# Rework of the last FFN token tile and the expert-combine tail: processing order, work split, residual-tile homes and semaphore counts

A Trainium2 kernel in raw Bass, reviewed for correctness before it was run.

## The reference

~~~python
import numpy as np
import jax
import jax.numpy as jnp
def _softmax(x, axis=-1):
    return jax.nn.softmax(x, axis=axis)
def _gelu(x):
    return jax.nn.gelu(x, approximate=True)
def _silu(x):
    return jax.nn.silu(x)
def _sigmoid(x):
    return jax.nn.sigmoid(x)
def _layernorm(x, axis=-1, eps=1e-05):
    m = jnp.mean(x, axis=axis, keepdims=True)
    v = jnp.var(x, axis=axis, keepdims=True)
    return (x - m) / jnp.sqrt(v + eps)
def _scatter_add(tgt, idx, src, axis=0):
    return tgt.at[idx].add(src)
def _segment_sum(src, seg, n):
    return jax.ops.segment_sum(src, seg, n)
kernel_name = 'mk_gnn_ffn_d1_gnn_r8_ff7541'
def setup_inputs(seed: int=0):
    np.random.seed(seed)
    _w = jnp.asarray
    def _rec_inputs():
        import jax
        import jax.numpy as jnp
        _gk = jax.random.key(seed)
        x = -8.776e-05 + 1 * jax.random.normal(jax.random.fold_in(_gk, 1), (1250, 512), jnp.float32)
        _s = jax.random.randint(jax.random.fold_in(_gk, 2), (20000,), 0, 1250, jnp.int32)
        _d = jax.random.randint(jax.random.fold_in(_gk, 3), (20000,), 0, 1250, jnp.int32)
        _loop = jnp.arange(1250, dtype=jnp.int32)
        src = jnp.concatenate([_s, _d, _loop])
        dst = jnp.concatenate([_d, _s, _loop])
        _o = jnp.argsort(dst, stable=True)
        src = src[_o]
        dst = dst[_o]
        return (x, src, dst)
    x, src, dst = _rec_inputs()
    def _L0_gnn_setup():
        import jax, jax.numpy as jnp
        import numpy as np
        N, E, D = (1250, 20000, 512)
        def _graph_conv_max(x, src, dst, W_rel, b, W_root):
            agg = jax.ops.segment_max(x[src], dst, num_segments=N)
            agg = jnp.where(jnp.isfinite(agg), agg, 0.0)
            return agg @ W_rel.T + b + x @ W_root.T
        key = jax.random.key(seed)
        ks = jax.random.split(key, 8)
        x = jax.random.normal(ks[0], (N, D), dtype=jnp.float32)
        edge_index = jax.random.randint(ks[1], (2, E), 0, N, dtype=jnp.int64)
        s = 1.0 / np.sqrt(D)
        W1_rel = jax.random.uniform(ks[2], (D, D), jnp.float32, -s, s)
        b1 = jax.random.uniform(ks[3], (D,), jnp.float32, -s, s)
        W1_root = jax.random.uniform(ks[4], (D, D), jnp.float32, -s, s)
        W2_rel = jax.random.uniform(ks[5], (D, D), jnp.float32, -s, s)
        b2 = jax.random.uniform(ks[6], (D,), jnp.float32, -s, s)
        W2_root = jax.random.uniform(ks[7], (D, D), jnp.float32, -s, s)
        return {'x': x, 'edge_index': edge_index, 'W1_rel': W1_rel, 'b1': b1, 'W1_root': W1_root, 'W2_rel': W2_rel, 'b2': b2, 'W2_root': W2_root}
    _L0_gnn_all = _L0_gnn_setup()
    _L0_gnn_in = {k: v for k, v in _L0_gnn_all.items() if k in ('W1_rel', 'b1', 'W1_root', 'W2_rel', 'b2', 'W2_root')}
    del _L0_gnn_all
    def _L0_ffn_setup():
        import jax, jax.numpy as jnp
        import numpy as np
        B, T, D = (4, 1024, 512)
        E, F, CAP = (8, 256, 512)
        key = jax.random.key(seed)
        ks = jax.random.split(key, 6)
        s = 0.02
        return {'x': jax.random.normal(ks[0], (B, T, D), dtype=jnp.float32), 'Wr': jax.random.normal(ks[1], (D, E), dtype=jnp.float32) * s, 'W1': jax.random.normal(ks[2], (E, D, F), dtype=jnp.float32) * s, 'b1': jax.random.normal(ks[3], (E, F), dtype=jnp.float32) * s, 'W2': jax.random.normal(ks[4], (E, F, D), dtype=jnp.float32) * s, 'b2': jax.random.normal(ks[5], (E, D), dtype=jnp.float32) * s}
    _L0_ffn_all = _L0_ffn_setup()
    _L0_ffn_in = {k: v for k, v in _L0_ffn_all.items() if k in ('Wr', 'W1', 'b1', 'W2', 'b2')}
    del _L0_ffn_all
    return {'x': x, 'src': src, 'dst': dst, 'L0_gnn_W1_rel': _L0_gnn_in['W1_rel'], 'L0_gnn_b1': _L0_gnn_in['b1'], 'L0_gnn_W1_root': _L0_gnn_in['W1_root'], 'L0_gnn_W2_rel': _L0_gnn_in['W2_rel'], 'L0_gnn_b2': _L0_gnn_in['b2'], 'L0_gnn_W2_root': _L0_gnn_in['W2_root'], 'L0_ffn_Wr': _L0_ffn_in['Wr'], 'L0_ffn_W1': _L0_ffn_in['W1'], 'L0_ffn_b1': _L0_ffn_in['b1'], 'L0_ffn_W2': _L0_ffn_in['W2'], 'L0_ffn_b2': _L0_ffn_in['b2']}
def reference(x, src, dst, L0_gnn_W1_rel, L0_gnn_b1, L0_gnn_W1_root, L0_gnn_W2_rel, L0_gnn_b2, L0_gnn_W2_root, L0_ffn_Wr, L0_ffn_W1, L0_ffn_b1, L0_ffn_W2, L0_ffn_b2):
    import jax
    import jax.numpy as jnp
    def _L0_gnn_ref(x, edge_index, W1_rel, b1, W1_root, W2_rel, b2, W2_root):
        import jax, jax.numpy as jnp
        import numpy as np
        N, E, D = (1250, 20000, 512)
        def _graph_conv_max(x, src, dst, W_rel, b, W_root):
            agg = jax.ops.segment_max(x[src], dst, num_segments=N)
            agg = jnp.where(jnp.isfinite(agg), agg, 0.0)
            return agg @ W_rel.T + b + x @ W_root.T
        src, dst = (edge_index[0], edge_index[1])
        h = jax.nn.relu(_graph_conv_max(x, src, dst, W1_rel, b1, W1_root))
        h = jax.nn.relu(_graph_conv_max(h, src, dst, W2_rel, b2, W2_root))
        return h
    def _L0_ffn_ref(x, Wr, W1, b1, W2, b2):
        import jax, jax.numpy as jnp
        import numpy as np
        B, T, D = (4, 1024, 512)
        E, F, CAP = (8, 256, 512)
        Bb, Tt, Dd = x.shape
        N = Bb * Tt
        C = min(CAP, N)
        x_flat = x.reshape(N, Dd)
        logits = x_flat @ Wr
        probs = jax.nn.softmax(logits, axis=0)
        vals, idx = jax.lax.top_k(probs.T, C)
        selected = x_flat[idx]
        h = jax.nn.gelu(jnp.einsum('ecd,edf->ecf', selected, W1) + b1[:, None, :], approximate=False)
        out_e = jnp.einsum('ecf,efd->ecd', h, W2) + b2[:, None, :]
        weighted = vals[..., None] * out_e
        output = jnp.zeros_like(x_flat).at[idx.reshape(-1)].add(weighted.reshape(-1, Dd))
        return output.reshape(Bb, Tt, Dd)
    edge_index = jnp.stack([src, dst])
    x = x + _L0_gnn_ref(_layernorm(x, axis=-1), edge_index, L0_gnn_W1_rel, L0_gnn_b1, L0_gnn_W1_root, L0_gnn_W2_rel, L0_gnn_b2, L0_gnn_W2_root)
    x = x + _L0_ffn_ref(_layernorm(x, axis=-1)[None], L0_ffn_Wr, L0_ffn_W1, L0_ffn_b1, L0_ffn_W2, L0_ffn_b2)[0]
    return x
_drawn_inputs = setup_inputs
def setup_inputs(seed=0):
    import zlib
    import numpy as np
    out = dict(_drawn_inputs(seed))
    spreads = {}
    factors = {'L0_gnn_b1': 6.703,
     'L0_gnn_b2': 3.95,
     'L0_ffn_Wr': 8.0,
     'L0_ffn_W1': 8.0,
     'L0_ffn_b1': 64.0,
     'L0_ffn_W2': 8.0,
     'L0_ffn_b2': 64.0}
    for name, (base, spread) in spreads.items():
        noise = np.random.default_rng([zlib.crc32(name.encode()), seed]).standard_normal(out[name].shape)
        drawn = base * np.exp(spread * noise) if base else spread * noise
        out[name] = jnp.asarray(drawn.astype(out[name].dtype))
    for name, factor in factors.items():
        out[name] = (out[name] * factor).astype(out[name].dtype)
    return out
~~~

## The kernel before

This version passed the check below.

Parts that the change does not touch are left out, as marked.

~~~python
import concourse.bass as bass
from concourse import mybir
from contextlib import ExitStack
F32, I32, BF16 = mybir.dt.float32, mybir.dt.int32, mybir.dt.bfloat16
ALU, ACT, AX = mybir.AluOpType, mybir.ActivationFunctionType, mybir.AxisListType
P = 128
N, E, D = 1250, 41250, 512
C = D // P
NX, F = 8, 256
FC = F // P
CAP = 512
NQ = -(-N // P)
NS = NQ * P
LIGHT = N - (NQ - 1) * P
SHADOW = P - LIGHT
DROWS = 125
DLEN = E // DROWS
SLOTS = 12
MAXR = 64
UNROLL = 4
AHEAD = 10
PEELED = 3 * UNROLL
MINR = PEELED + UNROLL + 1
RUN = MAXR + SLOTS + 4
ZERO = N
TROWS = N + 1 + P
BIG = 3.4028235e38
EPS = 1e-5
GROUP = 2
SUBS = SLOTS // GROUP
NW = NX // 2
LATE = 6
NPE, NDV = 3, 3
NAC = NX - NPE - NDV
SPANS = ((0, LIGHT), (P, NS))
SHIFTS = (28, 24, 20, 16, 12, 8, 4, 0)
NEWTON = 3
RSQRT = 4 + 2 * NEWTON
J = P // NX
NC = 10
CN = N // NC
KP = 2
TC = NC * KP
PAIRS = TC // 2
LCAP = 40
LW = MAXR + 8
LPAD = LCAP + 16
FIXED = 5
MINP = 2 * (FIXED + 1)
NEG = -3e38
PARTS = ((0, 112), (112, CN))
# ... lines 52 to 62 left out
def build(nc, x, src, dst, w1_rel, b1, w1_root, w2_rel, b2, w2_root, wr, fw1, fb1, fw2, fb2, out):
    with ExitStack() as ctx:
        def sb(name, shape, dt=F32):
            return ctx.enter_context(nc.sbuf_tensor(name, shape, dt))
        def ps(name, shape, dt=F32):
            return ctx.enter_context(nc.psum_tensor(name, shape, dt))
        def sem(name):
            return ctx.enter_context(nc.semaphore(name))
        def dram(name, shape, dt=F32):
            return nc.dram_tensor(name, shape, dt, kind="Internal").ap()
# ... lines 73 to 92 left out
        HID = NX * FC * P
# ... lines 94 to 118 left out
        LT = sb("LT", [P, NS])
# ... lines 120 to 122 left out
        big_x = big[:, 0:NQ * D].rearrange("p (q d) -> p q d", q=NQ)
        big_rows = big[:, NQ * D:NQ * D + NQ * DLEN].rearrange("p (q d) -> p q d", q=NQ)
        big_w = big[:, 0:4 * C * D].rearrange("p (w c d) -> p w c d", w=4, c=C)
        big_xs = big[:, 0:NQ * 2 * D].rearrange("p (q a d) -> p q a d", q=NQ, a=2)
        big_xs2 = big[:, 0:NQ * 2 * D].rearrange("p (q k) -> p q k", q=NQ)
        ystage = big[:, 4 * D:(4 + NX) * D].rearrange("p (e d) -> p e d", e=NX)
        ahead = big[:, 14 * D:18 * D].rearrange("p (a u d) -> p a u d", a=2, u=2)
        xload, rload = ahead[:, 0, :, :], ahead[:, 1, :, :]
        yt = big[:, D:3 * D].rearrange("p (u d) -> p u d", u=2)
        x2all = big[:, 10 * D:20 * D].rearrange("p (q d) -> p q d", q=NQ)
        dg = mem[:, 0:2 * NPE * P].rearrange("p (u e m) -> p u e m", u=2, e=NPE)
        wT = mem[0:NX, 2 * NPE * P:2 * NPE * P + NS]
        prob, above = (hst[:, i * NQ * NX:(i + 1) * NQ * NX].rearrange("p (q e) -> p q e", e=NX) for i in range(2))
        cuts = hst[:, 2 * NQ * NX:2 * NQ * NX + 2 * NX].rearrange("p (a e) -> p a e", a=2)
        one_of = ident[:, 0:P:J]
        scaled = [mem[:, i:i + 2 * D].rearrange("p (u d) -> p u d", u=2) for i in (HID, HID + 6 * D)]
        row_t, row_j, row_y = (mem[:, HID + i * 3 * D:HID + i * 3 * D + NS] for i in range(3))
        wraw = weights[:, 8 * C * D:12 * C * D].rearrange("p (w c d) -> p w c d", w=4, c=C)
        dstA, dstB = LT[0:DROWS, 0:DLEN].bitcast(I32), LT[0:DROWS, DLEN:2 * DLEN]
        brow = acc[0:1, :, :]
        bias3, ones3 = sb("bias3", [3, 2, D], BF16), sb("ones3", [3, P], BF16)
        bparts = [m[0:1, 0:D].bitcast(BF16).rearrange("p (l d) -> p l d", l=2) for m in
                  (xin, rootT[:, :, :].rearrange("p c m -> p (c m)"), x2t)]
        wrs, wrx = sb("wrs", [P, C, NX]), sb("wrx", [P, C, NX, J])
        b1r = sb("b1r", [NX * FC, P])
# ... lines 148 to 198 left out
        th, Tv, ti = sb("th", [P, 1], I32), sb("Tv", [P, 1], I32), sb("ti", [P, 1], I32)
        thf, Cv = sb("thf", [P, 1]), sb("Cv", [P, 1])
        cn = sb("cn", [P, 1])
        wtok = sb("wtok", [P, NQ, NX])
        prow = ps("prow", [P, 3 * 512])
        pt0, pt1, pg = (prow[:, 512 * i:512 * i + 512] for i in range(3))
        pp = [ps("pp0", [P, 2, 512]), ps("pp1", [P, 2, 512])]
        ph, po = ([pp[i][:, u, :] for u in range(2)] for i in range(2))
        pl = ps("pl", [P, 512])
        names = """x dst small dnx gt gfree gedge gmax edge general w fw tab tab2 x2m src dstf rec recs xs xsd
            ready done init fin rin rT rTe aT aTe gn h sc xl x2 x2s xn nT nTe lg lge hb ge hx hxe b1 h2 hT hTe rp r2
            ob oe fb2 gd bn rc hs nmx exp apart_s warm apart_g apart_v x2l y out
            neg bits bias pairs pa ga merge""".split()
        S = {n: sem("s_" + n) for n in names}
        s_gather = [sem(f"s_gather{j}") for j in range(SLOTS)]
        s_ic = [sem(f"s_ic{h}") for h in range(SUBS)]
        s_od = [sem(f"s_od{u}") for u in range(2)]
        s_sel, s_hot = ([sem(f"{n}{u}") for u in range(2)] for n in ("s_sel", "s_hot"))
        s_rows = [sem(f"s_rows{q}") for q in range(NQ)]
# ... lines 218 to 223 left out
        def after(eng, chain, n):
            eng.wait_ge(chain.sem, n)
        s.dma_start(dstA[:, :], dst.rearrange("(r l) -> r l", r=DROWS)).then_inc(S["dst"], 16)
        a.dma_start(dnexti[0:DROWS - 1, :], dst.rearrange("(r l) -> r l", r=DROWS)[1:DROWS, 0:2]).then_inc(S["dnx"], 16)
        a.dma_start(srcp[0:1, 0:E], src.rearrange("(a n) -> a n", a=1)).then_inc(S["src"], 16)
        a.dma_start(brow[0:1, 0, :], b1.rearrange("(a n) -> a n", a=1)).then_inc(S["small"], 16)
        a.dma_start(brow[0:1, 1, :], b2.rearrange("(a n) -> a n", a=1)).then_inc(S["small"], 16)
        a.dma_start(wrs[:, :, :], wr.rearrange("(c p) e -> p c e", p=P)).then_inc(S["small"], 16)
        a.dma_start(b1r[:, :], fb1.rearrange("e (f p) -> (e f) p", p=P)).then_inc(S["small"], 16)
        def rsqrt_steps(res, var, ve, tmp):
            yield v.tensor_scalar(ve[:, :], var, EPS, None, ALU.add)
# ... lines 235 to 272 left out
        for tab in (tab1, tab2):
            for i in range(2):
                a.dma_start(tab[ZERO:ZERO + 1, i, :], zrow[:, :]).then_inc(S["tab"], 16)
        a.dma_start(srcp[0:1, E:E + RUN], zrow[:, 0:RUN].bitcast(I32)).then_inc(S["src"], 16)
        a.dma_start(rootd[0, 0:1, :], zrow[:, 0:D]).then_inc(S["hs"], 16)
        after(a, cg, n_neg)
# ... lines 279 to 286 left out
        n_nident = ca.do(a.activation(nident[:, :], ident[:, :], ACT.Copy, scale=-1.0))
        v.wait_ge(S["dst"], 16)
        n_dstB = cv.link(v.tensor_copy(dstB[:, :], dstA[:, :]))
        after(s, cv, n_dstB)
        s.dma_start(dstf, dstB[:, :]).then_inc(S["dstf"], 16)
        cv.link(v.memset(dnext[:, :], float(N)))
        v.wait_ge(S["dnx"], 16)
        cv.link(v.tensor_copy(dnext[0:DROWS - 1, :], dnexti[0:DROWS - 1, 0:1]))
        cv.do(v.tensor_tensor(uns[:, 0:1], dstB[:, DLEN - 1:DLEN], dnext[0:DROWS, :], ALU.is_gt))
        cv.do(v.scalar_tensor_tensor(junk[0:DROWS, NS - DLEN:NS - 1], dstB[:, 0:DLEN - 1], 0.0, dstB[:, 1:DLEN],
                                     ALU.add, ALU.is_gt, accum_out=uns[:, 1:2]))
        HQ = NQ // 2
        xc = x.rearrange("(c p) d -> p c d", p=CN)
        for lo, hi in PARTS:
            s.dma_start(big_x[lo:hi, 0:HQ, :], xc[lo:hi, 0:HQ, :]).then_inc(S["x"], 16)
        s.wait_ge(s_rows[NQ - 1], 16)
        for lo, hi in PARTS:
            s.dma_start(big_x[lo:hi, HQ:NQ, :], xc[lo:hi, HQ:NQ, :]).then_inc(S["x"], 16)
        s.dma_start(tab1[0:N, 0, :], x).then_inc(S["tab"], 16)
        for i, w in enumerate((w1_rel, w1_root, w2_rel, w2_root)):
            s.dma_start(wraw[:, i, :, :], w.rearrange("(c p) i -> p c i", p=P)).then_inc(S["w"], 16)
# ... lines 308 to 320 left out
        after(g, cv, n_rowi)
        g.wait_ge(S["dstf"], 16)
        for q in range(NQ):
            if q == NQ - 1:
                g.wait_ge(S["small"], 64)
            g.indirect_dma_start(big_rows[:, q, :], None, dstf,
                                 bass.IndirectOffsetOnAxis(rowi[:, q:q + 1], 0)).then_inc(s_rows[q], 16)
        cg.do(g.memset(ones3[:, :], 1.0))
        cg.link(g.tensor_copy(bparts[0], brow))
# ... lines 330 to 379 left out
        for q in range(NQ):
# ... lines 381 to 389 left out
            g.indirect_dma_start(recd, bass.IndirectOffsetOnAxis(ranki[0:m, q:q + 1], 0), rec[0:m, q, :],
                                 None).then_inc(S["rec"], 16)
        v.wait_ge(S["x"], 64)
        cv.link(v.memset(mv[:, :, :], 1.0))
# ... lines 394 to 401 left out
        n_mean = cv.do(v.scalar_tensor_tensor(nmean[:, :], mv[:, :, 0], -1.0, rstd[:, :], ALU.mult, ALU.mult))
        s.wait_ge(S["rec"], 16 * NQ)
        s.dma_start(recs[0:LIGHT, 0, :], recd[0:LIGHT, :]).then_inc(S["recs"], 16)
        s.dma_start(recs[LIGHT:P, 0, :], recd[N - SHADOW:N, :]).then_inc(S["recs"], 16)
        s.dma_start(recs[:, 1:NQ, :], recd[LIGHT:N, :].rearrange("(q p) c -> p q c", p=P)).then_inc(S["recs"], 16)
        s.dma_start(k0i[:, :], recd[N - SHADOW - 1:N - SHADOW, 2:3].to_broadcast([P, 1])).then_inc(S["recs"], 16)
        after(a, cg, n_neg)
        after(a, cv, n_mean)
# ... lines 410 to 413 left out
        for lo, hi in PARTS:
            s.dma_start(tab1[0:N, 1, :].rearrange("(c p) d -> p c d", p=CN)[lo:hi], big_x[lo:hi, :, :])\
                .then_inc(S["tab"], 16)
        after(a, ca, n_norm)
        n_high = [ca.do(a.activation(hot[0:CN, c, 0, :], big_x[0:CN, c, :], ACT.Copy)) for c in range(NC)]
# ... lines 419 to 423 left out
        for i, wt in enumerate((wrel[0], wroot[0], wrel[1], wroot[1])):
            for k in range(C):
# ... lines 426 to 431 left out
                evs.append(ca.do(a.activation(wt[:, k, :], b[:, :], ACT.Copy)))
        t.wait_ge(S["small"], 64)
        after(t, ca, n_row)
        a.wait_ge(S["small"], 64)
        n_wrx = ca.do(a.activation(wrx[:, :, :, :], wrs[:, :, :].unsqueeze(3).to_broadcast([P, C, NX, J]), ACT.Copy))
        n_wraw = ct.n
# ... lines 438 to 458 left out
        for c in range(NC):
            low(c)
            if c + 2 < NC:
                middle(c + 2)
        v.wait_ge(S["recs"], 64)
        cv.do(v.tensor_copy(k0[:, :], k0i[:, :]))
        cv.do(v.tensor_copy(sdeg[:, :], recs[:, :, 2]))
# ... lines 466 to 477 left out
        after(g, cv, n)
        g.wait_ge(S["src"], 32)
        for q in range(NQ):
            g.indirect_dma_start(runs[:, q, :], None, srcp,
                                 bass.IndirectOffsetOnAxis(starti[:, q:q + 1], 1)).then_inc(s_run[q], 16)
        cv.do(v.memset(cap[:, 0:NQ - 1], -BIG))
        cv.link(v.tensor_scalar(k0s[:, :], shm[:, :], 2.0, -1.0, ALU.mult, ALU.add))
# ... lines 485 to 667 left out
        for l in range(2):
# ... lines 669 to 734 left out
            with s.Fori(0, 1):
                s.sem_inc(S["apart_s"], 1)
            g.wait_ge(S["general"], l + 1)
            table = (tab1, tab2)[l].rearrange("n a d -> (n a) d")
            if l == 0:
                after(g, ca, n_idx1)
            else:
                g.wait_ge(S["xsd"], 16 * NQ)
                g.wait_ge(S["tab2"], 16 * NQ)
                g.wait_ge(S["x2s"], 16)
            if l == 0:
                r1g = g.value_load(meta1[0:1, NQ:NQ + 1], min_val=NQ * MINP // 2, max_val=NQ * LCAP // 2)
# ... lines 747 to 750 left out
            def gathers(i, h):
# ... lines 752 to 756 left out
                for j in range(h * GROUP, (h + 1) * GROUP):
                    g.indirect_dma_start(rings[l][:, j, :], None, table,
                                         bass.IndirectOffsetOnAxis(ic[:, j:j + 1], 0)).then_inc(s_gather[j], 16)
            with g.Fori(0, n_groups // SUBS) as i:
                for h in range(SUBS):
# ... lines 762 to 775 left out
            with v.If(good_v == 0):
                if l == 0:
                    v.wait_ge(S["bits"], 32)
                    after(v, ca, n_idxf)
                v.wait_ge(S["gt"], 32 * l + 16)
                v.memset(maxima, -BIG).then_inc(S["gmax"], 1)
                v.wait_ge(S["gmax"], 3 * l + 1)
                v.sem_inc(S["gfree"], 1)
                with v.Fori(0, DROWS) as r:
                    v.wait_ge(S["gedge"], r * 32 + (DROWS * 32 * l + 32))
                    v.sem_inc(S["apart_v"], 1)
                    with v.Fori(0, DLEN) as e:
# ... lines 788 to 790 left out
                        v.tensor_tensor(col, col, rows[:, bass.ds(vs, 1), :].rearrange("p n j -> p (n j)"), ALU.max)\
                            .then_inc(S["edge"], 1)
                        v.wait_ge(S["edge"], 1)
                        v.sem_clear(S["edge"])
                    v.sem_inc(S["gfree"], 1)
                v.tensor_scalar(rows, maxima, -BIG, None, ALU.is_gt).then_inc(S["gmax"], 1)
                v.wait_ge(S["gmax"], 3 * l + 2)
                v.tensor_tensor(maxima, maxima, rows, ALU.mult).then_inc(S["gmax"], 1)
                v.wait_ge(S["gmax"], 3 * l + 3)
            r8v = v.value_load(meta1[0:1, NQ:NQ + 1], min_val=NQ * MINP // 2, max_val=NQ * LCAP // 2) * 2 if l else 0
            def pe_pair(q, j):
# ... lines 802 to 807 left out
            def pool_pair(r, first=None):
# ... lines 809 to 814 left out
                else:
                    v.scalar_tensor_tensor(accg, carry[:, :].unsqueeze(1).to_broadcast([P, 2, D]), first, pair,
                                           ALU.min, ALU.max).then_inc(S["done"], 2)
            def vec_tile_1(q, u):
                first, last = isinstance(q, int) and q == 0, isinstance(q, int) and q == NQ - 1
# ... lines 820 to 855 left out
                if first:
                    v.wait_ge(S["fin"], 1)
                    cv.link(v.tensor_copy(carry[:, :], agg[:, :]))
            def one_round(r, side=0, alternating=True):
                v.wait_ge(S["ready"], r8v + r + 1)
                v.wait_ge(S["done"], r8v + r + (SLOTS - 1 if alternating else SLOTS))
                v.tensor_tensor(acc[:, side, :], acc[:, side, :], rings[l][:, bass.ds(r % SLOTS, 1), :].rearrange("p a d -> p (a d)"),
                                ALU.max).then_inc(S["done"], 1)
# ... lines 864 to 869 left out
            def add_and_moments(q):
# ... lines 871 to 876 left out
                v.wait_ge(S["xl"], (q + 1) * 32)
                v.wait_ge(S["x2s"], q * 16 + 16)
                v.tensor_tensor(hst[:, :], pg, rl, ALU.add).then_inc(S["h2"], 1)
                v.wait_ge(S["h2"], q + 1)
                v.scalar_tensor_tensor(x2t[:, :], hst[:, :], 0.0, xl, ALU.max, ALU.add).then_inc(S["x2"], 1)
                v.wait_ge(S["x2"], q + 1)
                v.bn_stats(st2[:, :], x2t[:, :]).then_inc(S["bn"], 1)
                v.wait_ge(S["bn"], 2 * q + 1)
                v.sem_inc(S["apart_v"], 1)
# ... lines 886 to 896 left out
            def vec_tile(q):
# ... lines 898 to 905 left out
                col = cap[:, q:q + 1]
                v.tensor_scalar(acc[:, 0, :], carry[:, :], col, None, ALU.min).then_inc(S["init"], 1)
                v.tensor_scalar(acc[:, 1, :], carry[:, :], col, None, ALU.min).then_inc(S["init"], 1)
                v.wait_ge(S["init"], 3 * q + 2)
                v.sem_inc(S["apart_v"], 1)
# ... lines 911 to 926 left out
                v.wait_ge(S["gd"], q + 1)
                v.scalar_tensor_tensor(agg[:, :], acc[:, 0, :], BIG, agg[:, :], ALU.min, ALU.mult).then_inc(S["fin"], 1)
                v.wait_ge(S["fin"], k + q + 1)
                if first:
# ... lines 931 to 975 left out
            def root_product(q, cs):
# ... lines 977 to 979 left out
                for c in cs:
                    t.matmul(pg, rootT[:, c, :], wroot[0][:, c, :], start=False, stop=False)
            def neighbours(q):
                t.wait_ge(S["fin"], l * NQ + (q + 1))
                four(pt1, agg, "aT")
            def neighbours_product(q, cs=range(C)):
                k = l * NQ
                if cs[0] == 0:
# ... lines 988 to 996 left out
                four(pt1, hst, "hT")
            def next_root_product(q, cs):
                if cs[0] == 0:
                    t.wait_ge(S["hTe"], q + 1)
                    t.matmul(pl[:, :], ones3[:, :], bias3[:, 1, :], start=True, stop=False)
                for c in cs:
                    ins = t.matmul(pl[:, :], xnT[:, c, :], wroot[1][:, c, :], start=False, stop=c == C - 1)
                if cs[-1] == C - 1:
                    ins.then_inc(S["rp"], 1)
            def ffn(q, between):
                t.wait_ge(S["xn"], q + 1)
                four(pt0, xin, "nT")
                t.wait_ge(S["nTe"], q + 1)
                for c in range(C):
                    ins = t.matmul(pl[:, 0:P], wrx[:, c, :, :].rearrange("p e j -> p (e j)"), xnT[:, c, :],
                                   start=c == 0, stop=c == C - 1)
                ins.then_inc(S["lg"], 1)
                def up(w):
                    if w >= 2:
# ... lines 1016 to 1026 left out
                def down(w):
                    t.wait_ge(S["hxe"], q * NW + (w + 1))
                    for e in range(2 * w, 2 * w + 2):
                        if e >= 2:
                            t.wait_ge(S["oe"], q * NX + (e - 1))
                        for f in range(FC):
                            ins = t.matmul(po[e % 2][:, :], hT[:, e * FC + f, :], w2s[:, e, f, :],
# ... lines 1034 to 1036 left out
                up(1)
                flip(0)
                up(2)
                down(0)
                flip(1)
                up(3)
                flip(2)
                down(1)
                flip(3)
                between()
                down(2)
                down(3)
            if l == 0:
                def pairs(q, u, js):
                    for j in js:
                        if j == 0:
                            t.wait_ge(s_hot[u], q // 2 * 2 + 2)
                        if j > 1 or not isinstance(q, int) or q:
                            t.wait_ge(S["pa"], q * PAIRS + (j - 1))
                        for k in range(KP):
                            for w in range(3):
# ... lines 1058 to 1088 left out
            else:
                t.wait_ge(S["fw"], 32 * NX + 16)
                def neighbours_product_0():
                    t.wait_ge(S["fin"], NQ + 1)
                    four(pt1, agg, "aT")
                    t.wait_ge(S["aTe"], NQ + 1)
                    for c in range(C):
                        ins = t.matmul(pg, aggT[:, c, :], wrel[1][:, c, :], start=c == 0, stop=c == C - 1)
                    ins.then_inc(S["gn"], 1)
                neighbours_product_0()
                for q in range(NQ - 2):
                    ffn(q, lambda: (neighbours(q + 1), neighbours_product(q + 1)))
                ffn(NQ - 2, lambda: None)
                neighbours(NQ - 1)
                neighbours_product(NQ - 1)
                ffn(NQ - 1, lambda: None)
            def background(q):
                a.dma_start(xsd[bass.ds(q, 1), :, :].rearrange("a p d -> (a p) d"),
                            big_xs[:, bass.ds(q, 1), 0, :].rearrange("p a d -> p (a d)")).then_inc(S["xsd"], 16)
                a.dma_start(tab2[bass.ds(q * (N // NQ), N // NQ), 0, :], x[bass.ds(q * (N // NQ), N // NQ), :])\
                    .then_inc(S["tab2"], 16)
            def next_selectors(q, u):
                a.wait_ge(S["pairs"], q * PAIRS + PAIRS)
                a.dma_start(sel[u].rearrange("p k m -> p (k m)"), ttd[bass.ds(q + 2, 1), :].to_broadcast([P, TC * P]))\
                    .then_inc(s_sel[u], 16)
            def expert_weights(e):
                a.dma_start(w2s[:, bass.ds(e, 1), :, :].rearrange("p a c f -> p (a c) f"),
                            fw2[bass.ds(e, 1), :, :].rearrange("a (c p) f -> p (a c) f", p=P)).then_inc(S["fw"], 16)
            def own_rows(q):
                a.activation(xin[:, :], big_xs[:, bass.ds(q, 1), 1, :].rearrange("p a d -> p (a d)"), ACT.Copy)\
                    .then_inc(S["rin"], 1)
                a.wait_ge(S["rT"], q + 1)
                a.activation(rootT[:, :, :].rearrange("p c m -> p (c m)"), pt0, ACT.Copy).then_inc(S["rTe"], 1)
            def act_tile_1(q, u=None, expert=False, last=False):
                a.wait_ge(S["aT"], q + 1)
                a.activation(aggT[:, :, :].rearrange("p c m -> p (c m)"), pt1, ACT.Copy).then_inc(S["aTe"], 1)
                if u is not None:
                    one_hot(q + 2, u)
# ... lines 1127 to 1130 left out
                a.wait_ge(S["hT"], q + 1)
                a.activation(xnT[:, :, :].rearrange("p c m -> p (c m)"), pt1, ACT.Copy).then_inc(S["hTe"], 1)
                background(q)
                if expert:
                    expert_weights(q)
                a.wait_ge(S["rp"], q + 1)
                a.wait_ge(S["hs"], 16 * q + 16)
                a.activation(x2t[:, :], pl[:, :], ACT.Copy).then_inc(S["r2"], 1)
                a.wait_ge(S["r2"], q + 1)
                a.dma_start(rootd[bass.ds(q, 1), :, :].rearrange("a p d -> (a p) d"), x2t[:, :]).then_inc(S["hs"], 16)
                if not last:
                    own_rows(q + 1)
            def load_ahead(q):
                for m, d in ((xload, xsd), (rload, rootd)):
                    if isinstance(q, int):
                        a.dma_start(m[:, q % 2, :], d[q, :, :]).then_inc(S["xl"], 16)
                    else:
                        a.dma_start(m[:, bass.ds(q % 2, 1), :].rearrange("p u d -> p (u d)"),
                                    d[bass.ds(q, 1), :, :].rearrange("a p d -> (a p) d")).then_inc(S["xl"], 16)
            def evacuate_agg(q):
                a.wait_ge(S["aT"], NQ + q + 1)
                a.activation(aggT[:, :, :].rearrange("p c m -> p (c m)"), pt1, ACT.Copy).then_inc(S["aTe"], 1)
            def act_tile_2(q):
                last = isinstance(q, int) and q == NQ - 1
                a.activation(warm[:, 0:1], shm[:, :], ACT.Gelu).then_inc(S["warm"], 1)
                a.wait_ge(S["nT"], q + 1)
                a.activation(xnT[:, :, :].rearrange("p c m -> p (c m)"), pt0, ACT.Copy).then_inc(S["nTe"], 1)
                if last:
                    a.activation(warm[:, 1:2], shm[:, :], ACT.Exp).then_inc(S["warm"], 1)
                a.wait_ge(S["lg"], q + 1)
                a.activation(LT[:, bass.ds(q * P, P)], pl[:, 0:P], ACT.Copy).then_inc(S["lge"], 1)
                if last:
                    a.wait_ge(S["nmx"], 2)
# ... lines 1164 to 1170 left out
                    a.wait_ge(S["hx"], q * NW + (w + 1))
                    a.activation(hT[:, 4 * w:4 * w + 4, :].rearrange("p c m -> p (c m)"), pt0, ACT.Copy)\
                        .then_inc(S["hxe"], 1)
                def downs(w):
                    if w % 2 == 0:
                        a.wait_ge(s_od[w // 2], q * 16)
                    for e in range(2 * w, 2 * w + 2):
                        a.wait_ge(S["ob"], q * NX + (e + 1))
                        a.activation(ystage[:, e, :], po[e % 2][:, :], ACT.Copy).then_inc(S["oe"], 1)
                    if w % 2:
                        a.wait_ge(S["oe"], q * NX + (2 * w + 2))
                        e = 2 * w - 2
                        a.dma_start(yd[bass.ds(q, 1), :, e:e + 4, :].rearrange("a p e d -> (a p) (e d)"),
                                    ystage[:, e:e + 4, :].rearrange("p e d -> p (e d)")).then_inc(s_od[w // 2], 16)
                gelus(0)
                gelus(1)
                flipped(0)
                gelus(2)
                downs(0)
                flipped(1)
                a.wait_ge(S["x2"], q + 1)
                a.dma_start(x2d[bass.ds(q, 1), :, :].rearrange("a p d -> (a p) d"), x2t[:, :])\
                    .then_inc(S["x2s"], 16)
                if not last:
                    load_ahead(q + 1)
                gelus(3)
                flipped(2)
                downs(1)
                flipped(3)
                if q < NQ - 2:
                    evacuate_agg(q + 1)
                downs(2)
                downs(3)
            if l == 0:
                a.dma_start(tab2[N + 1:TROWS, :, :].rearrange("n a d -> (n a) d"), x[0:2 * P, :])\
                    .then_inc(S["x2s"], 16)
                after(a, ct, n_wraw)
                a.wait_ge(S["general"], 1)
                own_rows(0)
                for q in range(NQ):
                    if q + 2 < NQ:
                        next_selectors(q, q % 2)
                    act_tile_1(q, q % 2 if q + 2 < NQ else None, expert=q < NX - 1, last=q == NQ - 1)
            else:
                load_ahead(0)
                evacuate_agg(0)
                for q in range(NQ - 2):
                    act_tile_2(q)
                act_tile_2(NQ - 2)
                evacuate_agg(NQ - 1)
                act_tile_2(NQ - 1)
        v.wait_ge(S["lge"], NQ)
        cv.link(v.tensor_reduce(mxl[:, 2:3], LT[:, NS - P:], AX.X, ALU.max))
        cv.link(v.tensor_reduce(mxl[:, 0:1], mxl[:, :], AX.X, ALU.max))
        v.tensor_scalar(nmx[:, :], mxl[:, 0:1], -1.0, None, ALU.mult).then_inc(S["nmx"], 1)
        v.tensor_scalar(row_y, LT[:, :], -1.0, mxl[:, 0:1], ALU.mult, ALU.add).then_inc(S["nmx"], 1)
        v.wait_ge(S["nmx"], 2)
        cv.link(v.memset(row_y[:, LIGHT:P], BIG))
        def digits(row, thr, op):
            cv.link(v.tensor_scalar(row_t, row, thr, None, op, ALU.add, accum_out=cn[:, :]))
# ... lines 1231 to 1274 left out
        after(v, ca, n_above)
        cv.link(v.tensor_tensor(above, above, pg[:, 0:NX].unsqueeze(1).to_broadcast([P, NQ, NX]), ALU.is_ge))
        n = cv.do(v.tensor_tensor(wtok[:, :, :], above, prob, ALU.mult))
        after(a, cv, n)
        after(v, cv, n)
        after(t, cv, n)
        flat = [ph[0], ph[1], pl]
        for q in range(NQ):
            n_flat = ct.do(t.transpose(flat[q // 4][0:NX, q % 4 * P:q % 4 * P + P], wtok[:, q, :], ident[:, :]))
        UQ = NQ // 2
        def load(q):
            s.dma_start(late[:, q % LATE, :, :].rearrange("p e d -> p (e d)"),
                        yd[q, :, :, :].rearrange("p e d -> p (e d)")).then_inc(s_yl[q % LATE], 16)
        s.wait_ge(S["fin"], 2 * NQ)
        s.wait_ge(S["gn"], 2 * NQ)
        for u in range(2):
            s.wait_ge(s_od[u], 16 * (NQ - 1))
        load(0)
        s.wait_ge(S["xn"], NQ)
        s.wait_ge(S["x2s"], 16 * NQ + 16)
        for q in range(NQ - 2):
            s.dma_start(x2all[:, NQ - 1 - q, :], x2d[q, :, :]).then_inc(S["x2l"], 16)
        s.wait_ge(S["hx"], NQ * NW)
        load(2)
        load(3)
        after(s, cv, n_rowj)
        load(1)
        for u in range(2):
            s.wait_ge(s_od[u], 16 * NQ)
        for q in (NQ - 2, NQ - 1):
            s.dma_start(x2all[:, NQ - 1 - q, :], x2d[q, :, :]).then_inc(S["x2m"], 16)
        s.wait_ge(S["ob"], NQ * NX)
        load(4)
        load(5)
        s.wait_ge(S["x2l"], 16 * (NQ - 2))
        s.wait_ge(S["x2m"], 32)
        def loaded(q):
            s.wait_ge(s_yl[q % LATE], 16 * (q // LATE + 1))
            s.sem_inc(S["y"], 1)
        for q in range(LATE):
            loaded(q)
        for q in range(LATE, NQ):
            s.wait_ge(s_yv[(q - LATE) % 2], (q - LATE) // 2 + 2)
            load(q)
        for q in range(LATE, NQ):
            loaded(q)
        for i in range(UQ):
            for u in range(2):
                q = i * 2 + u
                a.wait_ge(s_free[u], i + 1)
                for e in range(NPE):
                    a.activation(dg[:, u, e, :], ident[:, :], ACT.Copy,
                                 scale=wtok[:, bass.ds(q, 1), e].rearrange("p a -> p a")).then_inc(s_dg[u], 1)
                if q == 0:
                    after(a, ct, n_flat)
                    for k, m in enumerate(flat):
                        hi = min(4 * P, NS - 4 * P * k)
                        n_wT = ca.do(a.activation(wT[:, 4 * P * k:4 * P * k + hi], m[0:NX, 0:hi], ACT.Copy))
                a.wait_ge(S["y"], q + 1)
                a.wait_ge(s_ya[u], i * NAC + NAC)
                for k in range(NAC):
                    a.activation(scaled[k][:, u, :], late[:, bass.ds(i % (LATE // 2) * 2 + u, 1), NPE + NDV + k, :].rearrange("p a d -> p (a d)"),
                                 ACT.Copy, scale=wtok[:, bass.ds(q, 1), NPE + NDV + k].rearrange("p a -> p a")).then_inc(s_ys[u], 1)
        t.wait_ge(S["fb2"], 16)
        for u in range(2):
            t.wait_ge(s_od[u], 16 * NQ)
        for u in range(2):
            t.sem_inc(s_free[u], 1)
        for i in range(UQ):
            for u in range(2):
                t.wait_ge(s_dg[u], NPE * i + NPE)
                t.wait_ge(S["y"], i * 2 + (u + 1))
                t.wait_ge(s_yv[u], i + 1)
                for e in range(NPE):
                    t.matmul(po[u][:, :], dg[:, u, e, :], late[:, bass.ds(i % (LATE // 2) * 2 + u, 1), e, :].rearrange("p a d -> p (a d)"),
                                   start=e == 0, stop=False)
                after(t, ca, n_wT)
                t.matmul(po[u][:, :], wT[:, (i * 2 + u) * P:(i * 2 + u) * P + P], b2x[:, :], start=False, stop=True)\
                    .then_inc(s_free[u], 1)
        for u in range(2):
            v.sem_inc(s_yv[u], 1)
            g.sem_inc(s_ya[u], NAC)
        for i in range(UQ):
            for u in range(2):
                q = i * 2 + u
                v.wait_ge(S["y"], i * 2 + (u + 1))
                v.wait_ge(s_ya[u], i * NAC + 2 * NAC)
                for e in range(NPE, NPE + NDV):
                    v.scalar_tensor_tensor(
                        yt[:, u, :], late[:, bass.ds(i % (LATE // 2) * 2 + u, 1), e, :].rearrange("p a d -> p (a d)"),
                        wtok[:, bass.ds(q, 1), e],
                        yt[:, u, :] if e > NPE else
                        x2all[:, bass.ds((NQ - 1 - u) - i * 2, 1), :].rearrange("p a d -> p (a d)"),
                        ALU.mult, ALU.add).then_inc(s_yc[u], 1)
                    v.wait_ge(s_yc[u], NDV * i + (e - NPE + 1))
                v.wait_ge(s_free[u], i + 2)
                v.sem_inc(S["apart_v"], 1)
                v.tensor_tensor(x2all[:, bass.ds((NQ - 1 - u) - i * 2, 1), :].rearrange("p a d -> p (a d)"),
                                yt[:, u, :], po[u][:, :], ALU.add).then_inc(s_yv[u], 1)
        g.wait_ge(S["x2l"], 16 * (NQ - 2))
        g.wait_ge(S["x2m"], 32)
        def share(q):
            for k in range(NAC):
                g.wait_ge(s_ys[q % 2], q // 2 * NAC + k + 1)
                if k:
                    g.wait_ge(s_ya[q % 2], q // 2 * NAC + NAC + k)
                g.tensor_tensor(x2all[:, NQ - 1 - q, :], x2all[:, NQ - 1 - q, :], scaled[k][:, q % 2, :], ALU.add)\
                    .then_inc(s_ya[q % 2], 1)
        share(0)
        share(1)
        for q in range(NQ):
            m = P if q else LIGHT
            if q + 2 < NQ:
                share(q + 2)
            g.wait_ge(s_yv[q % 2], q // 2 + 2)
            g.indirect_dma_start(out, bass.IndirectOffsetOnAxis(nodei[0:m, q:q + 1], 0),
                                 x2all[0:m, NQ - 1 - q, :], None).then_inc(S["out"], 16)
        g.wait_ge(S["out"], 16 * NQ)
NAMES = ["x", "src", "dst", "L0_gnn_W1_rel", "L0_gnn_b1", "L0_gnn_W1_root", "L0_gnn_W2_rel", "L0_gnn_b2",
         "L0_gnn_W2_root", "L0_ffn_Wr", "L0_ffn_W1", "L0_ffn_b1", "L0_ffn_W2", "L0_ffn_b2"]
def kernel(**inputs):
    import numpy as np
    import concourse.bacc as bacc
    from concourse.bass_utils import run_bass_kernel_spmd
    nc = bacc.Bacc("TRN2", target_bir_lowering=False, num_devices=1)
    arrays, args = {}, []
    for name in NAMES:
        a = np.ascontiguousarray(inputs[name])
        arrays[f"in_{name}"] = a
        args.append(nc.dram_tensor(f"in_{name}", a.shape, mybir.dt.from_np(a.dtype), kind="ExternalInput").ap())
    out = nc.dram_tensor("out_0", (N, D), F32, kind="ExternalOutput").ap()
# ... lines 1406 to 1408 left out
~~~

## The change

The last token tile's expert outputs stay in `ystage`, and its residual stays in `x2t`, instead of going through DRAM and back. The combine loop then takes tile 9 seventh, after six tiles already in `late`, so the reloads of tiles 6, 7 and 8 are hidden behind it. One expert moves from the Scalar/Pool pair to Vector (`NDV` 4, `NAC` 1). The last neighbour product moves into the middle of `ffn(NQ - 2)`, so tile 9's normalisation can start sooner.

~~~diff
--- before.py
+++ after.py
@@ -29,10 +29,11 @@
 GROUP = 2
 SUBS = SLOTS // GROUP
 NW = NX // 2
 LATE = 6
-NPE, NDV = 3, 3
+NPE, NDV = 3, 4
 NAC = NX - NPE - NDV
+ORDER = tuple(range(6)) + (NQ - 1,) + tuple(range(6, NQ - 1))
 SPANS = ((0, LIGHT), (P, NS))
 SHIFTS = (28, 24, 20, 16, 12, 8, 4, 0)
 NEWTON = 3
 RSQRT = 4 + 2 * NEWTON
@@ -128,15 +129,15 @@
         ystage = big[:, 4 * D:(4 + NX) * D].rearrange("p (e d) -> p e d", e=NX)
         ahead = big[:, 14 * D:18 * D].rearrange("p (a u d) -> p a u d", a=2, u=2)
         xload, rload = ahead[:, 0, :, :], ahead[:, 1, :, :]
         yt = big[:, D:3 * D].rearrange("p (u d) -> p u d", u=2)
-        x2all = big[:, 10 * D:20 * D].rearrange("p (q d) -> p q d", q=NQ)
+        x2home = [big[:, (19 - q) * D:(20 - q) * D] for q in range(NQ - 2)] + [big[:, 3 * D:4 * D], x2t[:, :]]
         dg = mem[:, 0:2 * NPE * P].rearrange("p (u e m) -> p u e m", u=2, e=NPE)
         wT = mem[0:NX, 2 * NPE * P:2 * NPE * P + NS]
         prob, above = (hst[:, i * NQ * NX:(i + 1) * NQ * NX].rearrange("p (q e) -> p q e", e=NX) for i in range(2))
         cuts = hst[:, 2 * NQ * NX:2 * NQ * NX + 2 * NX].rearrange("p (a e) -> p a e", a=2)
         one_of = ident[:, 0:P:J]
-        scaled = [mem[:, i:i + 2 * D].rearrange("p (u d) -> p u d", u=2) for i in (HID, HID + 6 * D)]
+        scaled = [mem[:, HID:HID + 2 * D].rearrange("p (u d) -> p u d", u=2)]
         row_t, row_j, row_y = (mem[:, HID + i * 3 * D:HID + i * 3 * D + NS] for i in range(3))
         wraw = weights[:, 8 * C * D:12 * C * D].rearrange("p (w c d) -> p w c d", w=4, c=C)
         dstA, dstB = LT[0:DROWS, 0:DLEN].bitcast(I32), LT[0:DROWS, DLEN:2 * DLEN]
         brow = acc[0:1, :, :]
@@ -204,9 +205,9 @@
         pt0, pt1, pg = (prow[:, 512 * i:512 * i + 512] for i in range(3))
         pp = [ps("pp0", [P, 2, 512]), ps("pp1", [P, 2, 512])]
         ph, po = ([pp[i][:, u, :] for u in range(2)] for i in range(2))
         pl = ps("pl", [P, 512])
-        names = """x dst small dnx gt gfree gedge gmax edge general w fw tab tab2 x2m src dstf rec recs xs xsd
+        names = """x dst small dnx gt gfree gedge gmax edge general w fw tab tab2 src dstf rec recs xs xsd
             ready done init fin rin rT rTe aT aTe gn h sc xl x2 x2s xn nT nTe lg lge hb ge hx hxe b1 h2 hT hTe rp r2
             ob oe fb2 gd bn rc hs nmx exp apart_s warm apart_g apart_v x2l y out
             neg bits bias pairs pa ga merge""".split()
         S = {n: sem("s_" + n) for n in names}
@@ -1002,9 +1003,9 @@
                 for c in cs:
                     ins = t.matmul(pl[:, :], xnT[:, c, :], wroot[1][:, c, :], start=False, stop=c == C - 1)
                 if cs[-1] == C - 1:
                     ins.then_inc(S["rp"], 1)
-            def ffn(q, between):
+            def ffn(q, between=None, amid=None):
                 t.wait_ge(S["xn"], q + 1)
                 four(pt0, xin, "nT")
                 t.wait_ge(S["nTe"], q + 1)
                 for c in range(C):
@@ -1042,10 +1043,13 @@
                 up(3)
                 flip(2)
                 down(1)
                 flip(3)
-                between()
+                if between:
+                    between()
                 down(2)
+                if amid:
+                    amid()
                 down(3)
             if l == 0:
                 def pairs(q, u, js):
                     for j in js:
@@ -1096,13 +1100,11 @@
                         ins = t.matmul(pg, aggT[:, c, :], wrel[1][:, c, :], start=c == 0, stop=c == C - 1)
                     ins.then_inc(S["gn"], 1)
                 neighbours_product_0()
                 for q in range(NQ - 2):
-                    ffn(q, lambda: (neighbours(q + 1), neighbours_product(q + 1)))
-                ffn(NQ - 2, lambda: None)
-                neighbours(NQ - 1)
-                neighbours_product(NQ - 1)
-                ffn(NQ - 1, lambda: None)
+                    ffn(q, between=lambda: (neighbours(q + 1), neighbours_product(q + 1)))
+                ffn(NQ - 2, amid=lambda: (neighbours(NQ - 1), neighbours_product(NQ - 1)))
+                ffn(NQ - 1)
             def background(q):
                 a.dma_start(xsd[bass.ds(q, 1), :, :].rearrange("a p d -> (a p) d"),
                             big_xs[:, bass.ds(q, 1), 0, :].rearrange("p a d -> p (a d)")).then_inc(S["xsd"], 16)
                 a.dma_start(tab2[bass.ds(q * (N // NQ), N // NQ), 0, :], x[bass.ds(q * (N // NQ), N // NQ), :])\
@@ -1176,9 +1178,9 @@
                         a.wait_ge(s_od[w // 2], q * 16)
                     for e in range(2 * w, 2 * w + 2):
                         a.wait_ge(S["ob"], q * NX + (e + 1))
                         a.activation(ystage[:, e, :], po[e % 2][:, :], ACT.Copy).then_inc(S["oe"], 1)
-                    if w % 2:
+                    if w % 2 and not last:
                         a.wait_ge(S["oe"], q * NX + (2 * w + 2))
                         e = 2 * w - 2
                         a.dma_start(yd[bass.ds(q, 1), :, e:e + 4, :].rearrange("a p e d -> (a p) (e d)"),
                                     ystage[:, e:e + 4, :].rearrange("p e d -> p (e d)")).then_inc(s_od[w // 2], 16)
@@ -1187,20 +1189,22 @@
                 flipped(0)
                 gelus(2)
                 downs(0)
                 flipped(1)
-                a.wait_ge(S["x2"], q + 1)
-                a.dma_start(x2d[bass.ds(q, 1), :, :].rearrange("a p d -> (a p) d"), x2t[:, :])\
-                    .then_inc(S["x2s"], 16)
                 if not last:
+                    a.wait_ge(S["x2"], q + 1)
+                    a.dma_start(x2d[bass.ds(q, 1), :, :].rearrange("a p d -> (a p) d"), x2t[:, :])\
+                        .then_inc(S["x2s"], 16)
                     load_ahead(q + 1)
                 gelus(3)
                 flipped(2)
                 downs(1)
                 flipped(3)
                 if q < NQ - 2:
                     evacuate_agg(q + 1)
                 downs(2)
+                if q == NQ - 2:
+                    evacuate_agg(q + 1)
                 downs(3)
             if l == 0:
                 a.dma_start(tab2[N + 1:TROWS, :, :].rearrange("n a d -> (n a) d"), x[0:2 * P, :])\
                     .then_inc(S["x2s"], 16)
@@ -1213,13 +1217,10 @@
                     act_tile_1(q, q % 2 if q + 2 < NQ else None, expert=q < NX - 1, last=q == NQ - 1)
             else:
                 load_ahead(0)
                 evacuate_agg(0)
-                for q in range(NQ - 2):
+                for q in range(NQ):
                     act_tile_2(q)
-                act_tile_2(NQ - 2)
-                evacuate_agg(NQ - 1)
-                act_tile_2(NQ - 1)
         v.wait_ge(S["lge"], NQ)
         cv.link(v.tensor_reduce(mxl[:, 2:3], LT[:, NS - P:], AX.X, ALU.max))
         cv.link(v.tensor_reduce(mxl[:, 0:1], mxl[:, :], AX.X, ALU.max))
         v.tensor_scalar(nmx[:, :], mxl[:, 0:1], -1.0, None, ALU.mult).then_inc(S["nmx"], 1)
@@ -1280,116 +1281,107 @@
         after(t, cv, n)
         flat = [ph[0], ph[1], pl]
         for q in range(NQ):
             n_flat = ct.do(t.transpose(flat[q // 4][0:NX, q % 4 * P:q % 4 * P + P], wtok[:, q, :], ident[:, :]))
-        UQ = NQ // 2
         def load(q):
             s.dma_start(late[:, q % LATE, :, :].rearrange("p e d -> p (e d)"),
                         yd[q, :, :, :].rearrange("p e d -> p (e d)")).then_inc(s_yl[q % LATE], 16)
         s.wait_ge(S["fin"], 2 * NQ)
         s.wait_ge(S["gn"], 2 * NQ)
         for u in range(2):
-            s.wait_ge(s_od[u], 16 * (NQ - 1))
+            s.wait_ge(s_od[u], 16 * (NQ - 2))
         load(0)
         s.wait_ge(S["xn"], NQ)
-        s.wait_ge(S["x2s"], 16 * NQ + 16)
-        for q in range(NQ - 2):
-            s.dma_start(x2all[:, NQ - 1 - q, :], x2d[q, :, :]).then_inc(S["x2l"], 16)
+        s.wait_ge(S["x2s"], 16 * NQ)
+        for q in range(NQ - 1):
+            s.dma_start(x2home[q], x2d[q, :, :]).then_inc(S["x2l"], 16)
         s.wait_ge(S["hx"], NQ * NW)
         load(2)
         load(3)
         after(s, cv, n_rowj)
         load(1)
-        for u in range(2):
-            s.wait_ge(s_od[u], 16 * NQ)
-        for q in (NQ - 2, NQ - 1):
-            s.dma_start(x2all[:, NQ - 1 - q, :], x2d[q, :, :]).then_inc(S["x2m"], 16)
         s.wait_ge(S["ob"], NQ * NX)
         load(4)
         load(5)
-        s.wait_ge(S["x2l"], 16 * (NQ - 2))
-        s.wait_ge(S["x2m"], 32)
-        def loaded(q):
-            s.wait_ge(s_yl[q % LATE], 16 * (q // LATE + 1))
+        s.wait_ge(S["x2l"], 16 * (NQ - 1))
+        for u in range(2):
+            s.wait_ge(s_od[u], 16 * (NQ - 1))
+        def loaded(p):
+            q = ORDER[p]
+            if q == NQ - 1:
+                s.wait_ge(S["oe"], NQ * NX)
+            else:
+                s.wait_ge(s_yl[q % LATE], 16 * (q // LATE + 1))
             s.sem_inc(S["y"], 1)
-        for q in range(LATE):
-            loaded(q)
-        for q in range(LATE, NQ):
+        for p in range(LATE + 1):
+            loaded(p)
+        for q in range(LATE, NQ - 1):
             s.wait_ge(s_yv[(q - LATE) % 2], (q - LATE) // 2 + 2)
             load(q)
-        for q in range(LATE, NQ):
-            loaded(q)
-        for i in range(UQ):
-            for u in range(2):
-                q = i * 2 + u
-                a.wait_ge(s_free[u], i + 1)
-                for e in range(NPE):
-                    a.activation(dg[:, u, e, :], ident[:, :], ACT.Copy,
-                                 scale=wtok[:, bass.ds(q, 1), e].rearrange("p a -> p a")).then_inc(s_dg[u], 1)
-                if q == 0:
-                    after(a, ct, n_flat)
-                    for k, m in enumerate(flat):
-                        hi = min(4 * P, NS - 4 * P * k)
-                        n_wT = ca.do(a.activation(wT[:, 4 * P * k:4 * P * k + hi], m[0:NX, 0:hi], ACT.Copy))
-                a.wait_ge(S["y"], q + 1)
-                a.wait_ge(s_ya[u], i * NAC + NAC)
-                for k in range(NAC):
-                    a.activation(scaled[k][:, u, :], late[:, bass.ds(i % (LATE // 2) * 2 + u, 1), NPE + NDV + k, :].rearrange("p a d -> p (a d)"),
-                                 ACT.Copy, scale=wtok[:, bass.ds(q, 1), NPE + NDV + k].rearrange("p a -> p a")).then_inc(s_ys[u], 1)
+        for p in range(LATE + 1, NQ):
+            loaded(p)
+        def expert(q, e):
+            return ystage[:, e, :] if q == NQ - 1 else late[:, q % LATE, e, :]
+        for p, q in enumerate(ORDER):
+            i, u = p // 2, p % 2
+            a.wait_ge(s_free[u], i + 1)
+            for e in range(NPE):
+                a.activation(dg[:, u, e, :], ident[:, :], ACT.Copy, scale=wtok[:, q, e:e + 1]).then_inc(s_dg[u], 1)
+            if p == 0:
+                after(a, ct, n_flat)
+                for k, m in enumerate(flat):
+                    hi = min(4 * P, NS - 4 * P * k)
+                    n_wT = ca.do(a.activation(wT[:, 4 * P * k:4 * P * k + hi], m[0:NX, 0:hi], ACT.Copy))
+            a.wait_ge(S["y"], p + 1)
+            a.wait_ge(s_ya[u], i * NAC + NAC)
+            for k in range(NAC):
+                a.activation(scaled[k][:, u, :], expert(q, NPE + NDV + k), ACT.Copy,
+                             scale=wtok[:, q, NPE + NDV + k:NPE + NDV + k + 1]).then_inc(s_ys[u], 1)
         t.wait_ge(S["fb2"], 16)
-        for u in range(2):
-            t.wait_ge(s_od[u], 16 * NQ)
+        t.wait_ge(S["oe"], NQ * NX)
         for u in range(2):
             t.sem_inc(s_free[u], 1)
-        for i in range(UQ):
-            for u in range(2):
-                t.wait_ge(s_dg[u], NPE * i + NPE)
-                t.wait_ge(S["y"], i * 2 + (u + 1))
-                t.wait_ge(s_yv[u], i + 1)
-                for e in range(NPE):
-                    t.matmul(po[u][:, :], dg[:, u, e, :], late[:, bass.ds(i % (LATE // 2) * 2 + u, 1), e, :].rearrange("p a d -> p (a d)"),
-                                   start=e == 0, stop=False)
-                after(t, ca, n_wT)
-                t.matmul(po[u][:, :], wT[:, (i * 2 + u) * P:(i * 2 + u) * P + P], b2x[:, :], start=False, stop=True)\
-                    .then_inc(s_free[u], 1)
+        for p, q in enumerate(ORDER):
+            i, u = p // 2, p % 2
+            t.wait_ge(s_dg[u], NPE * i + NPE)
+            t.wait_ge(S["y"], p + 1)
+            t.wait_ge(s_yv[u], i + 1)
+            for e in range(NPE):
+                t.matmul(po[u][:, :], dg[:, u, e, :], expert(q, e), start=e == 0, stop=False)
+            after(t, ca, n_wT)
+            t.matmul(po[u][:, :], wT[:, q * P:q * P + P], b2x[:, :], start=False, stop=True).then_inc(s_free[u], 1)
         for u in range(2):
             v.sem_inc(s_yv[u], 1)
             g.sem_inc(s_ya[u], NAC)
-        for i in range(UQ):
-            for u in range(2):
-                q = i * 2 + u
-                v.wait_ge(S["y"], i * 2 + (u + 1))
-                v.wait_ge(s_ya[u], i * NAC + 2 * NAC)
-                for e in range(NPE, NPE + NDV):
-                    v.scalar_tensor_tensor(
-                        yt[:, u, :], late[:, bass.ds(i % (LATE // 2) * 2 + u, 1), e, :].rearrange("p a d -> p (a d)"),
-                        wtok[:, bass.ds(q, 1), e],
-                        yt[:, u, :] if e > NPE else
-                        x2all[:, bass.ds((NQ - 1 - u) - i * 2, 1), :].rearrange("p a d -> p (a d)"),
-                        ALU.mult, ALU.add).then_inc(s_yc[u], 1)
-                    v.wait_ge(s_yc[u], NDV * i + (e - NPE + 1))
-                v.wait_ge(s_free[u], i + 2)
-                v.sem_inc(S["apart_v"], 1)
-                v.tensor_tensor(x2all[:, bass.ds((NQ - 1 - u) - i * 2, 1), :].rearrange("p a d -> p (a d)"),
-                                yt[:, u, :], po[u][:, :], ALU.add).then_inc(s_yv[u], 1)
-        g.wait_ge(S["x2l"], 16 * (NQ - 2))
-        g.wait_ge(S["x2m"], 32)
-        def share(q):
+        for p, q in enumerate(ORDER):
+            i, u = p // 2, p % 2
+            v.wait_ge(S["y"], p + 1)
+            v.wait_ge(s_ya[u], i * NAC + 2 * NAC)
+            for e in range(NPE, NPE + NDV):
+                v.scalar_tensor_tensor(yt[:, u, :], expert(q, e), wtok[:, q, e:e + 1],
+                                       yt[:, u, :] if e > NPE else x2home[q], ALU.mult, ALU.add).then_inc(s_yc[u], 1)
+                v.wait_ge(s_yc[u], NDV * i + (e - NPE + 1))
+            v.wait_ge(s_free[u], i + 2)
+            v.sem_inc(S["apart_v"], 1)
+            v.tensor_tensor(x2home[q], yt[:, u, :], po[u][:, :], ALU.add).then_inc(s_yv[u], 1)
+        g.wait_ge(S["x2l"], 16 * (NQ - 1))
+        g.wait_ge(S["x2"], NQ)
+        def share(p):
+            q = ORDER[p]
             for k in range(NAC):
-                g.wait_ge(s_ys[q % 2], q // 2 * NAC + k + 1)
+                g.wait_ge(s_ys[p % 2], p // 2 * NAC + k + 1)
                 if k:
-                    g.wait_ge(s_ya[q % 2], q // 2 * NAC + NAC + k)
-                g.tensor_tensor(x2all[:, NQ - 1 - q, :], x2all[:, NQ - 1 - q, :], scaled[k][:, q % 2, :], ALU.add)\
-                    .then_inc(s_ya[q % 2], 1)
+                    g.wait_ge(s_ya[p % 2], p // 2 * NAC + NAC + k)
+                g.tensor_tensor(x2home[q], x2home[q], scaled[k][:, p % 2, :], ALU.add).then_inc(s_ya[p % 2], 1)
         share(0)
         share(1)
-        for q in range(NQ):
+        for p, q in enumerate(ORDER):
             m = P if q else LIGHT
-            if q + 2 < NQ:
-                share(q + 2)
-            g.wait_ge(s_yv[q % 2], q // 2 + 2)
-            g.indirect_dma_start(out, bass.IndirectOffsetOnAxis(nodei[0:m, q:q + 1], 0),
-                                 x2all[0:m, NQ - 1 - q, :], None).then_inc(S["out"], 16)
+            if p + 2 < NQ:
+                share(p + 2)
+            g.wait_ge(s_yv[p % 2], p // 2 + 2)
+            g.indirect_dma_start(out, bass.IndirectOffsetOnAxis(nodei[0:m, q:q + 1], 0), x2home[q][0:m, :], None)\
+                .then_inc(S["out"], 16)
         g.wait_ge(S["out"], 16 * NQ)
 NAMES = ["x", "src", "dst", "L0_gnn_W1_rel", "L0_gnn_b1", "L0_gnn_W1_root", "L0_gnn_W2_rel", "L0_gnn_b2",
          "L0_gnn_W2_root", "L0_ffn_Wr", "L0_ffn_W1", "L0_ffn_b1", "L0_ffn_W2", "L0_ffn_b2"]
 def kernel(**inputs):
~~~

## The check

The check is the build for the chip, then a run in the instruction-level simulator with its race detector on. The run must end, and the outputs must be finite and agree with the reference within bounds. The ways it can end:

A. it passes
B. a data race: two accesses to the same memory (SBUF, PSUM or DRAM) that nothing orders, a PSUM bank conflict among them
C. a semaphore race: a wait that different increments can meet, or an increment or clear that is not ordered with a wait and can change what the wait sees
D. deadlock or hang: instructions wait on each other for ever, whether the build finds the cycle, the simulator stops, or the run times out
E. NaN or inf turns up in an output or on the way
F. wrong values: finite, but they differ from the reference by more than the check allows
G. a read of memory that was never written or still holds another tile's data, or an access out of bounds
H. the build refuses the kernel: no space, an operand or instruction that the hardware rules do not allow, or a check of the builder such as low-precision accumulation
I. the chip stops the program with an error

## The review, before the run

Constants: NQ=10, NX=8, LATE=6, NPE=3, NDV=4, NAC=1, and ORDER is 0..5, 9, 6, 7, 8.

**Least trusted: the new homes.** `x2home[0..7]` covers `big` 12D to 20D, the same places as before. Tile 8 moves to 3D:4D and tile 9 to `x2t`. `ystage` holds 4D:12D and `yt` holds D:3D, so neither overlaps these homes. Tile 8's load is issued after `s.wait_ge(S["xn"], NQ)`, while `ffn(9)` is still running. If an omitted line staged something of the FFN in 3D:4D, that would be a race. The visible earlier users include `big_x` and layer 0's `big_xs`, both read long before.

**`x2t`.**
- Vector writes it for tile 9 after `x2s` reaches 160, so store 8 has finished reading it.
- Pool overwrites it in `share(6)`. Pool has waited `S["x2"]` for 10, and also `s_ys` from Scalar.
- Scalar waited `nT` for 10, and Tensor had waited `xn` for 10, so the statistics and normalisation reads come first.

**Store counts.**
- `s_od[u]` now ends at 9·16 = 144. The waits are 128 before `load(0)`, 9·16 in `downs` for q=9, and 144 before `loaded`. All can be met, and each store waits for the one before.
- `x2s` is 16 for the table rows plus 9·16, which is 160. The visible waits are 16 on Pool, `16 * NQ` on sync and q·16+16 on Vector, at most 160.
- `x2l` gets nine loads, 144, matching both waits. No `x2m` wait is visible after the name is dropped.
- `yd[9]` and `x2d[9]` are never written, and no load reads them.

**`ystage` of tile 9.** Scalar fills it; `oe` ends at 80. `loaded(6)` waits `S["oe"]` for 80 before raising `y` to 7, and every reader waits `y` for p+1 = 7. Nothing writes 4D:12D afterwards.

**`late` reuse.** `load(q)` for q = 6, 7, 8 waits for `s_yv` of position q-6: [0]≥2, [1]≥2, [0]≥3. Vector reaches that increment only after `s_free` (Tensor done) and `s_ya` (Pool, hence Scalar, done). `s_yl` reaches 32 on slots 0 to 2, as `loaded` asks. The earlier `load(0)` is fenced by `gn` at 20; any weights still needed by `ffn(9)` were equally live before.

**Loop semaphores.**
- `s_ya` starts at 1 and gains one per share. Scalar needs i+1 and Vector i+2.
- `s_yc` gains four per tile, waited as 4i+1 to 4i+4.
- `s_dg` gains three per tile. `s_free` and `s_yv` start at 1 and gain one.
- Pool's `p // 2 + 2` matches.
- Experts 0–2, 3–6 and 7 cover all eight.

**PSUM.** `po` is first rewritten after `t.wait_ge(S["oe"], NQ * NX)`, so every Scalar evacuation is over. Later reuse waits `s_yv`. The same wait precedes the initial `s_free`, so `dg` cannot overwrite `hT` early.

**Moved neighbour product.**
- Tensor runs `down(2)`, the transposes into `pt1`, a wait for `aTe`, the product, then `down(3)`. Scalar runs `downs(2)`, `evacuate_agg(9)`, `downs(3)`. The orders agree.
- `down(3)` needs `oe` of 8q+5 and 8q+6, supplied by `downs(2)`, and `hxe` from `flipped(3)`, already done.
- `fin` of 20 comes from Vector's aggregation, which has no visible dependence on the down products. `pg` was read before `xn` of 9, which `ffn(8)` waits for.

**Progress of the tail.** Sync signals seven tiles without needing Vector's combine loop, then waits on positions 0 to 2. Pool's `share(7)` needs `y` of 8, reached once position 2 is done. No cycle.

**Operands and indices.** `wtok[:, q, e:e + 1]` is a [P,1] scalar. All Vector SBUF inputs start at partition 0, so the quadrant hazard on the Trainium skill's VectorE page does not arise. `wT`, `nodei`, `wtok` and `x2home` use tile q, while `s_free`, `s_yv`, `s_ya` and `s_dg` use position p. The 98-row case still follows q=0. `scaled[0]` overlays `row_t`, but Scalar waits for `wtok` first. Only the order of summation changes.

Chances: A 76, B 10, C 3, D 4, E 1, F 2, G 2, H 1, I 1.

Forecast: A

## The result

The version passed the check. It also gave the right result on a Trainium2 chip.

## Which parts matter

Each of these was run through the same check:

- the change without its part at lines 1191 to 1203 (from `a.wait_ge(S["x2"], q + 1)`) of the kernel before: deadlocked ("DeadlockException: Deadlock detected! / simulate(): machine quiescent with 7 timeline(s) still parked — deadlock: /   core 0 I-10497: parked on SemWait { wait: SyncWait { sync_type: semaphore, id: 129, ant_name: Some("s_gn"), wait_mode: sem_ge_imm, wait_value: Some(20), wait_reg: None }, receive_overhead_ns: 11 }")

## Why

The version passed, and one run with a part left out shows that the new Scalar sequence is essential.

**The moved neighbour product.**
- On Tensor, `ffn(NQ - 2, amid=...)` runs `down(2)`, then the aggregate transposes and the product of tile 9, then `down(3)`.
- On Scalar, `act_tile_2(8)` runs `downs(2)`, then `evacuate_agg(q + 1)` under `if q == NQ - 2:`, then `downs(3)`. The two orders match.
- `aTe` gets ten increments in the first layer. In the second it gets one from `evacuate_agg(0)`, eight from q = 0..7 and one from q = 8, which makes 20.

In the run without this part, the call for tile 9 is gone from both its old and its new place, so `aTe` stops at 19.
- Tensor, in code order, stands inside `amid()`, before `down(3)`. Its `aTe` wait for tile 9 is in a part left out above; `t.wait_ge(S["aTe"], NQ + 1)` is the visible counterpart for tile 0. The twentieth `gn` comes only after that wait.
- Scalar, by the code, has passed `downs(2)` and waits in `downs(3)` for `ob` of 8·8+7 = 71, which only Tensor's later `down(3)` can supply.
- Sync's `s.wait_ge(S["gn"], 2 * NQ)` also needs that twentieth `gn`.

The report names `s_gn` with value 20, which agrees. It does not say which engine that timeline belongs to.

Leaving the part out also restores tile 9's `x2d` store. That store stands in `act_tile_2(9)`, which Scalar does not reach in that run, so it does not explain the wait on `gn`.

A related slip, not run, would be to call `evacuate_agg(9)` after `downs(3)`. Scalar would then wait for `ob` before evacuating, while Tensor waits for `aTe` before `down(3)`: a true cycle.

**Homes and staging.** The old `x2all` put tile 9 at 10D and tile 8 at 11D, which are `ystage` experts 6 and 7. Tile 9's outputs now stay in `ystage` (4D:12D), so `x2home` moves those two tiles to `x2t` and 3D:4D. Keeping the old places would put residuals and live expert outputs in the same bytes (not run); a fence on `s_od` would not help, since the outputs now stay there until the combine reads them.

**Counts after dropping the stores.**
- Each `s_od` ends at 144, and its last waits ask 144.
- `x2s` ends at 16 + 144 = 160, which is what sync and Vector's tile 9 ask.
- `x2l` carries nine loads on one semaphore and is waited for at its full 144, so no partial count is trusted.
- A wait left at the old 160 on `s_od` or 176 on `x2s` could never be met (not run).

**`ystage` and `po`.** Copies for tile 9 are finished when `oe` is 80. `loaded(6)` waits for that before raising `y`, and Tensor waits for it before seeding `s_free`. Without the Tensor wait, the first combine matmuls would rest on Scalar's program order, in which the `dg` copies they wait for follow the evacuations of `po` (not run).

**Order against position.** `late`, `wtok`, `wT`, `nodei` and `x2home` go by tile `q`; `s_free`, `s_yv`, `s_ya`, `s_dg` and parity go by position `p`. Tiles 6, 7 and 8 reload slots 0, 1 and 2 after `s_yv` reports positions 0, 1 and 2. Vector's increment there follows `s_free`, which covers the Tensor reads, and `s_ya`, which through Pool's share covers the Scalar read.

**Not settled.** No run isolates the homes, the counts, `ORDER` or the `NDV` split. Their safety rests on reading together with the whole version's pass.

## On a chip

A simulator pass alone leaves open whether the chip's own timing keeps to the same orders; here the result states that this version also gave the right result on a Trainium2 chip. How many chip runs were made, and whether the reordering saves time, is not shown.

## The review in hindsight

The forecast was right. The deciding step was to lay the two engines side by side: "Tensor runs `down(2)`, the transposes into `pt1`, a wait for `aTe`, the product, then `down(3)`. Scalar runs `downs(2)`, `evacuate_agg(9)`, `downs(3)`. The orders agree." The run with a part left out confirms that the change needs this handoff, since it deadlocks with `s_gn` short of 20.

The review also followed the dropped stores through `s_od` and `x2s` to totals that meet their new waits. It traced the readers of `ystage` to the wait for `oe` at 80, and it kept tile indices apart from position counts.

One small weakness is that it checked the order of the handoff but not the total. It never counted `aTe` to 20 over the changed Scalar loop, where one call was removed after `act_tile_2(NQ - 2)` and one was added inside the function. That count is the one the ablation breaks. It gave its least trust to the homes of the residual tiles, on which no run above bears separately.

## What to carry to other kernels

When a producer step moves to another place in its engine's sequence, move its consumer to the matching place and list both engines' steps side by side. Then count the handoff semaphore over every trip, including calls that moved between a loop and a function body: one missing evacuation here left seven timelines parked. When stores are dropped, recount every wait on their semaphores, since one left above the new total can never be met, and look for any other hazard those waits were covering.
